# Chunk layout loads rebuilt as whole-height transfers, with start-up and last-gather scheduling adjusted

A Trainium2 kernel in raw Bass, reviewed for correctness before it was run.

## The reference

~~~python
import numpy as np
import jax
import jax.numpy as jnp
def _softmax(x, axis=-1):
    return jax.nn.softmax(x, axis=axis)
def _gelu(x):
    return jax.nn.gelu(x, approximate=True)
def _silu(x):
    return jax.nn.silu(x)
def _sigmoid(x):
    return jax.nn.sigmoid(x)
def _layernorm(x, axis=-1, eps=1e-05):
    m = jnp.mean(x, axis=axis, keepdims=True)
    v = jnp.var(x, axis=axis, keepdims=True)
    return (x - m) / jnp.sqrt(v + eps)
def _scatter_add(tgt, idx, src, axis=0):
    return tgt.at[idx].add(src)
def _segment_sum(src, seg, n):
    return jax.ops.segment_sum(src, seg, n)
kernel_name = 'mk_dlrm_tower_d1_rec_r8_53687d'
def setup_inputs(seed: int=0):
    np.random.seed(seed)
    _w = jnp.asarray
    def _rec_inputs():
        import jax
        import jax.numpy as jnp
        _tk = jax.random.key(seed)
        dense_ctx = jax.random.normal(jax.random.fold_in(_tk, 190), (512, 16), jnp.float32)
        ids = jnp.stack([jax.random.randint(jax.random.fold_in(_tk, 200 + f), (512,), 0, v, jnp.int32) for f, v in enumerate([12500, 12500, 1000, 12500, 1000, 125000, 12500, 1250, 1250, 12500, 1250, 125000, 12500, 1000, 1250, 1250, 1250, 12500, 12500, 125000, 125000, 1000, 12500, 12500, 1000, 1000, 1250, 125000, 1250, 1000, 1250, 1250, 1250, 1250, 1000, 125000, 1000, 1000, 125000])], axis=1)
        tbl_0 = 0.05 * jax.random.normal(jax.random.fold_in(_tk, 500 + 0), (12500, 16), jnp.float32)
        tbl_1 = 0.05 * jax.random.normal(jax.random.fold_in(_tk, 500 + 1), (12500, 16), jnp.float32)
        tbl_2 = 0.05 * jax.random.normal(jax.random.fold_in(_tk, 500 + 2), (1000, 16), jnp.float32)
        tbl_3 = 0.05 * jax.random.normal(jax.random.fold_in(_tk, 500 + 3), (12500, 16), jnp.float32)
        tbl_4 = 0.05 * jax.random.normal(jax.random.fold_in(_tk, 500 + 4), (1000, 16), jnp.float32)
        tbl_5 = 0.05 * jax.random.normal(jax.random.fold_in(_tk, 500 + 5), (125000, 16), jnp.float32)
        tbl_6 = 0.05 * jax.random.normal(jax.random.fold_in(_tk, 500 + 6), (12500, 16), jnp.float32)
        tbl_7 = 0.05 * jax.random.normal(jax.random.fold_in(_tk, 500 + 7), (1250, 16), jnp.float32)
        tbl_8 = 0.05 * jax.random.normal(jax.random.fold_in(_tk, 500 + 8), (1250, 16), jnp.float32)
        tbl_9 = 0.05 * jax.random.normal(jax.random.fold_in(_tk, 500 + 9), (12500, 16), jnp.float32)
        tbl_10 = 0.05 * jax.random.normal(jax.random.fold_in(_tk, 500 + 10), (1250, 16), jnp.float32)
        tbl_11 = 0.05 * jax.random.normal(jax.random.fold_in(_tk, 500 + 11), (125000, 16), jnp.float32)
        tbl_12 = 0.05 * jax.random.normal(jax.random.fold_in(_tk, 500 + 12), (12500, 16), jnp.float32)
        tbl_13 = 0.05 * jax.random.normal(jax.random.fold_in(_tk, 500 + 13), (1000, 16), jnp.float32)
        tbl_14 = 0.05 * jax.random.normal(jax.random.fold_in(_tk, 500 + 14), (1250, 16), jnp.float32)
        tbl_15 = 0.05 * jax.random.normal(jax.random.fold_in(_tk, 500 + 15), (1250, 16), jnp.float32)
        tbl_16 = 0.05 * jax.random.normal(jax.random.fold_in(_tk, 500 + 16), (1250, 16), jnp.float32)
        tbl_17 = 0.05 * jax.random.normal(jax.random.fold_in(_tk, 500 + 17), (12500, 16), jnp.float32)
        tbl_18 = 0.05 * jax.random.normal(jax.random.fold_in(_tk, 500 + 18), (12500, 16), jnp.float32)
        tbl_19 = 0.05 * jax.random.normal(jax.random.fold_in(_tk, 500 + 19), (125000, 16), jnp.float32)
        tbl_20 = 0.05 * jax.random.normal(jax.random.fold_in(_tk, 500 + 20), (125000, 16), jnp.float32)
        tbl_21 = 0.05 * jax.random.normal(jax.random.fold_in(_tk, 500 + 21), (1000, 16), jnp.float32)
        tbl_22 = 0.05 * jax.random.normal(jax.random.fold_in(_tk, 500 + 22), (12500, 16), jnp.float32)
        tbl_23 = 0.05 * jax.random.normal(jax.random.fold_in(_tk, 500 + 23), (12500, 16), jnp.float32)
        tbl_24 = 0.05 * jax.random.normal(jax.random.fold_in(_tk, 500 + 24), (1000, 16), jnp.float32)
        tbl_25 = 0.05 * jax.random.normal(jax.random.fold_in(_tk, 500 + 25), (1000, 16), jnp.float32)
        tbl_26 = 0.05 * jax.random.normal(jax.random.fold_in(_tk, 500 + 26), (1250, 16), jnp.float32)
        tbl_27 = 0.05 * jax.random.normal(jax.random.fold_in(_tk, 500 + 27), (125000, 16), jnp.float32)
        tbl_28 = 0.05 * jax.random.normal(jax.random.fold_in(_tk, 500 + 28), (1250, 16), jnp.float32)
        tbl_29 = 0.05 * jax.random.normal(jax.random.fold_in(_tk, 500 + 29), (1000, 16), jnp.float32)
        tbl_30 = 0.05 * jax.random.normal(jax.random.fold_in(_tk, 500 + 30), (1250, 16), jnp.float32)
        tbl_31 = 0.05 * jax.random.normal(jax.random.fold_in(_tk, 500 + 31), (1250, 16), jnp.float32)
        tbl_32 = 0.05 * jax.random.normal(jax.random.fold_in(_tk, 500 + 32), (1250, 16), jnp.float32)
        tbl_33 = 0.05 * jax.random.normal(jax.random.fold_in(_tk, 500 + 33), (1250, 16), jnp.float32)
        tbl_34 = 0.05 * jax.random.normal(jax.random.fold_in(_tk, 500 + 34), (1000, 16), jnp.float32)
        tbl_35 = 0.05 * jax.random.normal(jax.random.fold_in(_tk, 500 + 35), (125000, 16), jnp.float32)
        tbl_36 = 0.05 * jax.random.normal(jax.random.fold_in(_tk, 500 + 36), (1000, 16), jnp.float32)
        tbl_37 = 0.05 * jax.random.normal(jax.random.fold_in(_tk, 500 + 37), (1000, 16), jnp.float32)
        tbl_38 = 0.05 * jax.random.normal(jax.random.fold_in(_tk, 500 + 38), (125000, 16), jnp.float32)
        _rk = jax.random.fold_in(_tk, 7)
        W_top1 = 0.0693375 * jax.random.normal(jax.random.fold_in(_tk, 801), (208, 512), jnp.float32)
        W_top2 = 0.0441942 * jax.random.normal(jax.random.fold_in(_tk, 802), (512, 256), jnp.float32)
        W_top3 = 0.0625 * jax.random.normal(jax.random.fold_in(_tk, 803), (256, 1), jnp.float32)
        b_top1 = jnp.zeros((512,), jnp.float32)
        b_top2 = jnp.zeros((256,), jnp.float32)
        return (dense_ctx, ids, tbl_0, tbl_1, tbl_2, tbl_3, tbl_4, tbl_5, tbl_6, tbl_7, tbl_8, tbl_9, tbl_10, tbl_11, tbl_12, tbl_13, tbl_14, tbl_15, tbl_16, tbl_17, tbl_18, tbl_19, tbl_20, tbl_21, tbl_22, tbl_23, tbl_24, tbl_25, tbl_26, tbl_27, tbl_28, tbl_29, tbl_30, tbl_31, tbl_32, tbl_33, tbl_34, tbl_35, tbl_36, tbl_37, tbl_38, W_top1, b_top1, W_top2, b_top2, W_top3)
    dense_ctx, ids, tbl_0, tbl_1, tbl_2, tbl_3, tbl_4, tbl_5, tbl_6, tbl_7, tbl_8, tbl_9, tbl_10, tbl_11, tbl_12, tbl_13, tbl_14, tbl_15, tbl_16, tbl_17, tbl_18, tbl_19, tbl_20, tbl_21, tbl_22, tbl_23, tbl_24, tbl_25, tbl_26, tbl_27, tbl_28, tbl_29, tbl_30, tbl_31, tbl_32, tbl_33, tbl_34, tbl_35, tbl_36, tbl_37, tbl_38, W_top1, b_top1, W_top2, b_top2, W_top3 = _rec_inputs()
    def _L0_rec_setup():
        import jax, jax.numpy as jnp
        import numpy as np
        key = jax.random.key(seed)
        k1, k2, k3 = jax.random.split(key, 3)
        B, F0, D = (1024, 39, 16)
        L = 128
        hash_x = jax.random.normal(k1, (B, F0, D), dtype=jnp.float32)
        W0 = jax.random.normal(k2, (F0 * F0, L), dtype=jnp.float32) * 0.05
        W1 = jax.random.normal(k3, (F0 * (L // 2), L), dtype=jnp.float32) * 0.05
        return {'hash_x': hash_x, 'W0': W0, 'W1': W1}
    _L0_rec_all = _L0_rec_setup()
    _L0_rec_in = {k: v for k, v in _L0_rec_all.items() if k in ('W0', 'W1')}
    del _L0_rec_all
    return {'dense_ctx': dense_ctx, 'ids': ids, 'tbl_0': tbl_0, 'tbl_1': tbl_1, 'tbl_2': tbl_2, 'tbl_3': tbl_3, 'tbl_4': tbl_4, 'tbl_5': tbl_5, 'tbl_6': tbl_6, 'tbl_7': tbl_7, 'tbl_8': tbl_8, 'tbl_9': tbl_9, 'tbl_10': tbl_10, 'tbl_11': tbl_11, 'tbl_12': tbl_12, 'tbl_13': tbl_13, 'tbl_14': tbl_14, 'tbl_15': tbl_15, 'tbl_16': tbl_16, 'tbl_17': tbl_17, 'tbl_18': tbl_18, 'tbl_19': tbl_19, 'tbl_20': tbl_20, 'tbl_21': tbl_21, 'tbl_22': tbl_22, 'tbl_23': tbl_23, 'tbl_24': tbl_24, 'tbl_25': tbl_25, 'tbl_26': tbl_26, 'tbl_27': tbl_27, 'tbl_28': tbl_28, 'tbl_29': tbl_29, 'tbl_30': tbl_30, 'tbl_31': tbl_31, 'tbl_32': tbl_32, 'tbl_33': tbl_33, 'tbl_34': tbl_34, 'tbl_35': tbl_35, 'tbl_36': tbl_36, 'tbl_37': tbl_37, 'tbl_38': tbl_38, 'W_top1': W_top1, 'b_top1': b_top1, 'W_top2': W_top2, 'b_top2': b_top2, 'W_top3': W_top3, 'L0_rec_W0': _L0_rec_in['W0'], 'L0_rec_W1': _L0_rec_in['W1']}
def reference(dense_ctx, ids, tbl_0, tbl_1, tbl_2, tbl_3, tbl_4, tbl_5, tbl_6, tbl_7, tbl_8, tbl_9, tbl_10, tbl_11, tbl_12, tbl_13, tbl_14, tbl_15, tbl_16, tbl_17, tbl_18, tbl_19, tbl_20, tbl_21, tbl_22, tbl_23, tbl_24, tbl_25, tbl_26, tbl_27, tbl_28, tbl_29, tbl_30, tbl_31, tbl_32, tbl_33, tbl_34, tbl_35, tbl_36, tbl_37, tbl_38, W_top1, b_top1, W_top2, b_top2, W_top3, L0_rec_W0, L0_rec_W1):
    import jax
    import jax.numpy as jnp
    def _L0_rec_ref(hash_x, W0, W1):
        import jax, jax.numpy as jnp
        import numpy as np
        x0 = hash_x
        B, F0, D = x0.shape
        L = W0.shape[1]
        z0 = jnp.einsum('bid,bjd->bdij', x0, x0).reshape(B, D, F0 * F0)
        cur0 = jax.nn.relu(jnp.einsum('bdk,kl->bld', z0, W0))
        next_h, direct0 = jnp.split(cur0, 2, axis=1)
        Fk = next_h.shape[1]
        z1 = jnp.einsum('bid,bjd->bdij', x0, next_h).reshape(B, D, F0 * Fk)
        cur1 = jax.nn.relu(jnp.einsum('bdk,kl->bld', z1, W1))
        result = jnp.concatenate([direct0, cur1], axis=1)
        return jnp.sum(result, axis=-1)
    e = jnp.stack([tbl_0[ids[:, 0]], tbl_1[ids[:, 1]], tbl_2[ids[:, 2]], tbl_3[ids[:, 3]], tbl_4[ids[:, 4]], tbl_5[ids[:, 5]], tbl_6[ids[:, 6]], tbl_7[ids[:, 7]], tbl_8[ids[:, 8]], tbl_9[ids[:, 9]], tbl_10[ids[:, 10]], tbl_11[ids[:, 11]], tbl_12[ids[:, 12]], tbl_13[ids[:, 13]], tbl_14[ids[:, 14]], tbl_15[ids[:, 15]], tbl_16[ids[:, 16]], tbl_17[ids[:, 17]], tbl_18[ids[:, 18]], tbl_19[ids[:, 19]], tbl_20[ids[:, 20]], tbl_21[ids[:, 21]], tbl_22[ids[:, 22]], tbl_23[ids[:, 23]], tbl_24[ids[:, 24]], tbl_25[ids[:, 25]], tbl_26[ids[:, 26]], tbl_27[ids[:, 27]], tbl_28[ids[:, 28]], tbl_29[ids[:, 29]], tbl_30[ids[:, 30]], tbl_31[ids[:, 31]], tbl_32[ids[:, 32]], tbl_33[ids[:, 33]], tbl_34[ids[:, 34]], tbl_35[ids[:, 35]], tbl_36[ids[:, 36]], tbl_37[ids[:, 37]], tbl_38[ids[:, 38]]], axis=1)
    z = _L0_rec_ref(e, L0_rec_W0, L0_rec_W1)
    z = z.reshape(z.shape[0], -1)
    h = jnp.concatenate([z, dense_ctx], axis=1)
    h = jnp.maximum(h @ W_top1 + b_top1, 0.0)
    h = jnp.maximum(h @ W_top2 + b_top2, 0.0)
    y = h @ W_top3
    return y
_drawn_inputs = setup_inputs
def setup_inputs(seed=0):
    import zlib
    import numpy as np
    out = dict(_drawn_inputs(seed))
    spreads = {'b_top1': (0.0, 0.8), 'b_top2': (0.0, 0.457)}
    factors = {'tbl_0': 8.0,
     'tbl_1': 8.0,
     'tbl_2': 8.0,
     'tbl_3': 8.0,
     'tbl_4': 8.0,
     'tbl_5': 8.0,
     'tbl_6': 8.0,
     'tbl_7': 8.0,
     'tbl_8': 8.0,
     'tbl_9': 8.0,
     'tbl_10': 8.0,
     'tbl_11': 8.0,
     'tbl_12': 8.0,
     'tbl_13': 8.0,
     'tbl_14': 8.0,
     'tbl_15': 8.0,
     'tbl_16': 8.0,
     'tbl_17': 8.0,
     'tbl_18': 8.0,
     'tbl_19': 8.0,
     'tbl_20': 8.0,
     'tbl_21': 8.0,
     'tbl_22': 8.0,
     'tbl_23': 8.0,
     'tbl_24': 8.0,
     'tbl_25': 8.0,
     'tbl_26': 8.0,
     'tbl_27': 8.0,
     'tbl_28': 8.0,
     'tbl_29': 8.0,
     'tbl_30': 8.0,
     'tbl_31': 8.0,
     'tbl_32': 8.0,
     'tbl_33': 8.0,
     'tbl_34': 8.0,
     'tbl_35': 8.0,
     'tbl_36': 8.0,
     'tbl_37': 8.0,
     'tbl_38': 8.0,
     'L0_rec_W1': 8.0}
    for name, (base, spread) in spreads.items():
        noise = np.random.default_rng([zlib.crc32(name.encode()), seed]).standard_normal(out[name].shape)
        drawn = base * np.exp(spread * noise) if base else spread * noise
        out[name] = jnp.asarray(drawn.astype(out[name].dtype))
    for name, factor in factors.items():
        out[name] = (out[name] * factor).astype(out[name].dtype)
    return out
~~~

## The kernel before

This version passed the check below.

~~~python
from contextlib import ExitStack
import numpy as np
import concourse.bass as bass
from concourse import mybir
ALU = mybir.AluOpType
ACT = mybir.ActivationFunctionType
AX = mybir.AxisListType
F32 = mybir.dt.float32
F32R = mybir.dt.float32r
I32 = mybir.dt.int32
U32 = mybir.dt.uint32
P = 128
B = 512
F = 39
D = 16
HALF = 64
CB = 32
N = CB * D
CHUNKS = B // CB
SETS = 3
GP = SETS * F
SLOTS = -(-CB // SETS)
GW = SLOTS * D
SET_ROWS = [SLOTS, SLOTS, CB - 2 * SLOTS]
OFFSETS = F // 2 + 1
T0 = -(-OFFSETS // SETS)
T1 = -(-F // 2)
TILES = T0 + T1
LO = 64
XR = LO + F
DENSE = 16
M1, M2 = 512, 256
KINDS0 = "WWWW"
KINDS1 = "WVPWPVPVPVV"
GROUPS0 = [[t for t in (2 * g, 2 * g + 1) if t < T0] for g in range(len(KINDS0))]
GROUPS1 = [[T0 + 2 * g, T0 + 2 * g + 1] for g in range(len(KINDS1) - 2)] + [[TILES - 2], [TILES - 1]]
STEP = len(KINDS1) + len(KINDS0)
WIDE = 3
SPREADS = len(KINDS1) - WIDE
RING = 6
PAIRS = 3
SPREAD_AHEAD = 5
GATHER_AT = [0, 1, 2, 3, 4, 6, 8, 10, 11, 12, 13]
TURN = 4
EVICT1_AT = 2
EVICT0_AT = 5
REDUCE1_AT = 2
REDUCE0_AT = 6
HI_AT = 9
LO_AT = 8
MULT_AHEAD = 2
class Spot:
    def __init__(self, layer, chunk, parity, k, index, bases, before):
        self.layer, self.chunk, self.parity, self.k = layer, chunk, parity, k
        self.kind = (KINDS0, KINDS1)[layer][k]
        self.tiles = (GROUPS0, GROUPS1)[layer][k]
        self.last = k == len((KINDS0, KINDS1)[layer]) - 1
        self.ring = index % RING
        self.pair = index % PAIRS
        self.rows = GP if layer == 0 else P
        self.first = isinstance(chunk, int) and chunk == 0
        self.late = isinstance(chunk, int) and chunk >= CHUNKS - 2
        self.final = isinstance(chunk, int) and chunk == CHUNKS - 1
        self.bases, self.upto = bases, before
    def spreads(self):
        return self.chunk * SPREADS + self.k - WIDE + 1
    def count(self, kinds="WVP"):
        return sum(self.upto[x] for x in kinds) + sum(self.bases[x] for x in kinds)
def segment(groups, bases, start):
    seen, out = {"W": 0, "V": 0, "P": 0}, []
    for index, (layer, chunk, parity, k) in enumerate(groups, start):
        seen[(KINDS0, KINDS1)[layer][k]] += 1
        out.append(Spot(layer, chunk, parity, k, index, bases, dict(seen)))
    return out
def layer_groups(layer, chunk, parity):
    return [(layer, chunk, parity, k) for k in range(len((KINDS0, KINDS1)[layer]))]
def prologue():
    return segment(layer_groups(0, 0, 0) + layer_groups(0, 1, 1), {x: 0 for x in "WVP"}, 0)
def body(j):
    bases = {x: 2 * KINDS0.count(x) + j * (KINDS0 + KINDS1).count(x) for x in "WVP"}
    return segment(layer_groups(1, j, 0) + layer_groups(0, j + 2, 0)
                   + layer_groups(1, j + 1, 1) + layer_groups(0, j + 3, 1), bases, 2 * len(KINDS0))
def tail():
    bases = {x: 2 * KINDS0.count(x) + (CHUNKS - 2) * (KINDS0 + KINDS1).count(x) for x in "WVP"}
    return segment(layer_groups(1, CHUNKS - 2, 0) + layer_groups(1, CHUNKS - 1, 1), bases, 2 * len(KINDS0))
def head():
    return prologue() + body(0)[:TURN]
def turn(j):
    return body(j)[TURN:] + body(j + 2)[:TURN]
def rest():
    return tail()[TURN:]
def build(nc, ids, base, table, select, w0a, w0b, w1, wt1, bt1, wt2, bt2, wt3, dense, out):
    assert (2 * STEP) % RING == 0 and (2 * STEP) % PAIRS == 0
    with ExitStack() as ctx:
        def sb(name, shape, dt=F32):
            return ctx.enter_context(nc.sbuf_tensor(name, shape, dt))
        def sem(name):
            return ctx.enter_context(nc.semaphore(name))
        ids_sb = sb("ids_sb", [GP, CHUNKS * SLOTS], I32)
        base_sb = sb("base_sb", [GP, 1])
        rows_sb = sb("rows_sb", [GP, CHUNKS * SLOTS], U32)
        rows_now = sb("rows_now", [GP, 2, SLOTS], U32)
        found = sb("found", [GP, 2, GW])
        x_rows = nc.dram_tensor("x_rows", (2, 2 * F, N), F32, kind="Internal")
        x_three = sb("x_three", [GP, 2, N])
        x_turned = sb("x_turned", [GP, 2, T0, N])
        x_wide = sb("x_wide", [P, 2 * WIDE, N])
        x_parts = sb("x_parts", [XR, 2, N], F32R)
        select_sb = sb("select_sb", [XR, T1 - 2 * WIDE, P], F32R)
        w_sum = sb("w_sum", [P, TILES, P])
        w_hi = sb("w_hi", [P, TILES, P], F32R)
        w_lo = sb("w_lo", [P, TILES, P], F32R)
        z = sb("z", [P, RING, 2, N])
        staging = z[:, :, :, :].rearrange("p r a n -> p (r a n)")
        select_in = staging[0:XR, 0:(T1 - 2 * WIDE) * P]
        w0b_sb = staging[0:GP, TILES * P:(TILES + T0) * P].rearrange("p (t m) -> p t m", m=P)
        z_hi = sb("z_hi", [P, RING, 2, N], F32R)
        z_lo = sb("z_lo", [P, RING, 2, N], F32R)
        h = sb("h", [P, 2, N])
        direct = sb("direct", [HALF, N])
        cur1 = sb("cur1", [P, N])
        feat_a = sb("feat_a", [P, B])
        feat_b = sb("feat_b", [HALF + DENSE, B])
        wt1a_sb = sb("wt1a_sb", [P, M1])
        wt1b_sb = sb("wt1b_sb", [HALF + DENSE, M1])
        wt2_sb = sb("wt2_sb", [P, M1 // P, M2])
        wt3_sb = sb("wt3_sb", [P, M2 // P])
        bt1_sb = sb("bt1_sb", [P, M1 // P])
        bt2_sb = sb("bt2_sb", [P, M2 // P])
        y_sb = sb("y_sb", [1, B])
        spread = ctx.enter_context(nc.psum_tensor("spread", [P, PAIRS, 2, N], F32))
        acc0 = ctx.enter_context(nc.psum_tensor("acc0", [P, N], F32))
        acc1 = ctx.enter_context(nc.psum_tensor("acc1", [P, N], F32))
        hid1 = [z[:, m // 2, m % 2, :] for m in range(M1 // P)]
        hid2 = [z[:, 2, m, :] for m in range(M2 // P)]
        hid1_acc = [spread[:, m // 2, m % 2, :] for m in range(M1 // P)]
        hid2_acc = [spread[:, 2, m, :] for m in range(M2 // P)]
        ids_in = sem("ids_in")
        select_in_done = sem("select_in_done")
        w0_in = sem("w0_in")
        w1_in = sem("w1_in")
        mlp_in = sem("mlp_in")
        rows_ready = sem("rows_ready")
        rows_placed = sem("rows_placed")
        select_ready = sem("select_ready")
        wsum_ready = sem("wsum_ready")
        whi_ready = sem("whi_ready")
        wlo_ready = sem("wlo_ready")
        wlast_ready = sem("wlast_ready")
        gathered = [sem("gathered_even"), sem("gathered_odd")]
        gap_cleared = sem("gap_cleared")
        x_hi_done = sem("x_hi_done")
        x_lo_done = sem("x_lo_done")
        rows_out = [sem("rows_out_even"), sem("rows_out_odd")]
        x_in = [sem("x_even"), sem("x_odd")]
        x_wide_in = sem("x_wide_in")
        x_rest_in = [sem("x_rest_even"), sem("x_rest_odd")]
        spread_done = sem("spread_done")
        mult_done = sem("mult_done")
        hi_done = sem("hi_done")
        lo_done = {"V": sem("lo_done_vector"), "P": sem("lo_done_pool")}
        contracted = sem("contracted")
        h_ready = sem("h_ready")
        evicted = sem("evicted")
        reduced = sem("reduced")
        hid1_done = sem("hid1_done")
        hid1_relu = sem("hid1_relu")
        hid2_done = sem("hid2_done")
        hid2_relu = sem("hid2_relu")
        y_done = sem("y_done")
        y_ready = sem("y_ready")
        out_done = sem("out_done")
        n_rows, n_x, n_rest = SETS, 2 * SETS, SETS
        def dma_total(chunk, parity, per_chunk):
            return 8 * per_chunk * (chunk - parity) + 16 * per_chunk
        block = ctx.enter_context(nc.Block())
        @block.sync
        def _(sp):
            sp.dma_start(ids_sb[:, :], ids).then_inc(ids_in, 16)
            sp.dma_start(select_in, select).then_inc(select_in_done, 16)
            sp.dma_start(w_sum[:, T0:, :], w1).then_inc(w1_in, 16)
            for dst, src in ((wt1a_sb[:, :], wt1[HALF:HALF + P, :]),
                             (wt1b_sb[0:HALF, :], wt1[0:HALF, :]),
                             (wt1b_sb[HALF:, :], wt1[HALF + P:, :]),
                             (wt2_sb[:, :, :], wt2), (wt3_sb[:, :], wt3), (bt1_sb[:, :], bt1),
                             (bt2_sb[:, :], bt2), (feat_b[HALF:, :], dense)):
                sp.dma_start(dst, src).then_inc(mlp_in, 16)
            def lay_out(chunk, par):
                sp.wait_ge(gathered[par], dma_total(chunk, par, SLOTS))
                for s in range(SETS):
                    w = SET_ROWS[s] * D
                    sp.dma_start(x_rows[par, :, s * GW:s * GW + w].rearrange("(c f) n -> f c n", c=2),
                                 found[F * s:F * s + F, par, 0:w].unsqueeze(1).to_broadcast([F, 2, w])
                                 ).then_inc(rows_out[par], 16)
                sp.wait_ge(rows_out[par], dma_total(chunk, par, n_rows))
                def turned(tiles):
                    for a in range(SETS):
                        start = x_rows[par, SETS * tiles.start + a, 0:1]
                        yield (x_turned[F * a:F * a + F, par, tiles.start:tiles.stop, :],
                               bass.AP(start.tensor, start.offset, [[N, F], [SETS * N, len(tiles)], [1, N]]))
                for a in range(SETS):
                    sp.dma_start(x_three[F * a:F * a + F, par, :], x_rows[par, 0:F, :]).then_inc(x_in[par], 16)
                for dst, src in turned(range(0, 2)):
                    sp.dma_start(dst, src).then_inc(x_in[par], 16)
                for dst, src in turned(range(2, T0)):
                    sp.dma_start(dst, src).then_inc(x_rest_in[par], 16)
            def widen(par):
                for a in range(2):
                    start = x_rows[par, a, 0:1]
                    sp.dma_start(x_wide[HALF * a:HALF * a + HALF, :, :],
                                 bass.AP(start.tensor, start.offset, [[0, HALF], [2 * N, 2 * WIDE], [1, N]])
                                 ).then_inc(x_wide_in, 16)
            lay_out(0, 0)
            widen(0)
            lay_out(1, 1)
            with sp.Fori(0, CHUNKS - 3, 2) as j:
                for par in (0, 1):
                    sp.wait_ge(mult_done, 2 * len(KINDS0) + WIDE + (j + par) * STEP)
                    widen(1 - par)
                    lay_out(j + 2 + par, par)
            sp.wait_ge(mult_done, 2 * len(KINDS0) + WIDE + (CHUNKS - 2) * STEP)
            widen(1)
            sp.wait_ge(y_ready, 1)
            sp.dma_start(out, y_sb[:, :]).then_inc(out_done, 16)
            sp.wait_ge(out_done, 16)
        @block.gpsimd
        def _(pool):
            def place_rows(chunk, par):
                nc.gpsimd.tensor_copy(rows_now[:, par, :],
                                      rows_sb[:, bass.ds(chunk * SLOTS, SLOTS)]).then_inc(rows_placed, 1)
                pool.wait_ge(rows_placed, chunk + 1)
                pool.nop(nofuse=True)
            def gather(par, slots):
                for s in slots:
                    pool.indirect_dma_start(
                        out=found[:, par, s * D:s * D + D], out_offset=None, in_=table,
                        in_offset=bass.IndirectOffsetOnAxis(ap=rows_now[:, par, s:s + 1], axis=0)
                    ).then_inc(gathered[par], 16)
            def low_part(spot):
                r, n = spot.rows, len(spot.tiles)
                pool.wait_ge(hi_done, spot.count("VP"))
                nc.gpsimd.tensor_tensor(z_lo[0:r, spot.ring, 0:n], z[0:r, spot.ring, 0:n],
                                        z_hi[0:r, spot.ring, 0:n], ALU.subtract).then_inc(lo_done["P"], 1)
            pool.wait_ge(rows_ready, 1)
            place_rows(0, 0)
            gather(0, range(SLOTS))
            place_rows(1, 1)
            gather(1, range(SLOTS))
            pool.wait_ge(rows_out[0], dma_total(0, 0, n_rows))
            place_rows(2, 0)
            gather(0, range(SLOTS))
            with pool.Fori(0, CHUNKS - 5, 2) as j:
                for n, spot in enumerate(body(j)):
                    at, nxt = n % STEP, j + n // STEP + 3
                    par = 1 - n // STEP
                    if spot.kind == "P":
                        low_part(spot)
                    if at == 0:
                        pool.wait_ge(rows_out[par], dma_total(nxt - 2, par, n_rows))
                        place_rows(nxt, par)
                    gather(par, [s for s in range(SLOTS) if GATHER_AT[s] == at])
            for n, spot in enumerate(body(CHUNKS - 4) + tail()):
                if spot.kind == "P":
                    low_part(spot)
                if n == 0:
                    pool.wait_ge(rows_out[1], dma_total(CHUNKS - 3, 1, n_rows))
                    place_rows(CHUNKS - 1, 1)
                    gather(1, range(SLOTS))
        @block.scalar
        def _(act):
            act.dma_start(base_sb[:, :], base).then_inc(ids_in, 16)
            act.dma_start(w_sum[0:GP, 0:T0, :], w0a).then_inc(w0_in, 16)
            act.dma_start(w0b_sb[:, :, :], w0b).then_inc(w0_in, 16)
            act.wait_ge(select_in_done, 16)
            nc.scalar.activation(select_sb[:, :, :].rearrange("p t m -> p (t m)"), select_in,
                                 ACT.Copy).then_inc(select_ready, 1)
            act.wait_ge(wsum_ready, 1)
            nc.scalar.activation(w_hi[0:GP, 0:T0, :], w_sum[0:GP, 0:T0, :], ACT.Copy).then_inc(whi_ready, 1)
            act.wait_ge(w1_in, 16)
            nc.scalar.activation(w_hi[:, T0:, :], w_sum[:, T0:, :], ACT.Copy).then_inc(whi_ready, 1)
            def x_hi(chunk, par):
                act.wait_ge(x_in[par], dma_total(chunk, par, n_x))
                if not isinstance(chunk, int) or chunk >= 2:
                    act.wait_ge(spread_done, (chunk - 1) * SPREADS)
                nc.scalar.activation(x_parts[0:F, par, :], x_three[0:F, par, :],
                                     ACT.Copy).then_inc(x_hi_done, 1)
            def high_part(spot):
                act.wait_ge(mult_done, spot.count())
                r, n = spot.rows, len(spot.tiles)
                nc.scalar.activation(z_hi[0:r, spot.ring, 0:n], z[0:r, spot.ring, 0:n],
                                     ACT.Copy).then_inc(hi_done, 1)
            def evict0(chunk, par, groups_done, reduced_before):
                act.wait_ge(contracted, groups_done)
                nc.scalar.activation(h[0:HALF, par, :], acc0[0:HALF, :], ACT.Relu).then_inc(h_ready, 1)
                nc.scalar.activation(h[HALF:P, par, :], acc0[0:HALF, :], ACT.Relu).then_inc(h_ready, 1)
                if reduced_before is not None:
                    act.wait_ge(reduced, reduced_before)
                nc.scalar.activation(direct[:, :], acc0[HALF:P, :], ACT.Relu).then_inc(evicted, 1)
            def evict1(j, groups_done):
                act.wait_ge(contracted, groups_done)
                act.wait_ge(reduced, 2 * j + 1)
                nc.scalar.activation(cur1[:, :], acc1[:, :], ACT.Relu).then_inc(evicted, 1)
            def run(spots):
                for n, spot in enumerate(spots):
                    if spot.kind in "VP":
                        high_part(spot)
                    if spot.layer == 0:
                        continue
                    before = spot.count() - 1 - spot.k
                    if spot.k == HI_AT and not spot.late:
                        x_hi(spot.chunk + 2, spot.parity)
                    if spot.k == EVICT1_AT and not spot.first:
                        evict1(spot.chunk - 1, before if spot.final else before - len(KINDS0))
                    if spot.k == EVICT0_AT and not spot.final:
                        evict0(spot.chunk + 1, 1 - spot.parity, before, 2 * spot.chunk + 1)
            act.wait_ge(gap_cleared, 1)
            x_hi(0, 0)
            lead = len(prologue())
            run(head()[:2])
            x_hi(1, 1)
            run(head()[2:lead])
            evict0(0, 0, len(KINDS0), None)
            run(head()[lead:])
            with act.Fori(0, CHUNKS - 3, 2) as j:
                run(turn(j))
            run(rest())
            evict1(CHUNKS - 1, tail()[-1].count())
            act.wait_ge(mlp_in, 16 * 8)
            for m in range(M1 // P):
                act.wait_ge(hid1_done, M1 // P + m + 1)
                nc.scalar.activation(hid1[m], hid1_acc[m], ACT.Relu, bias=bt1_sb[:, m:m + 1]).then_inc(hid1_relu, 1)
            for m in range(M2 // P):
                act.wait_ge(hid2_done, m + 1)
                nc.scalar.activation(hid2[m], hid2_acc[m], ACT.Relu, bias=bt2_sb[:, m:m + 1]).then_inc(hid2_relu, 1)
            act.wait_ge(y_done, 1)
            nc.scalar.activation(y_sb[:, :], acc0[0:1, :], ACT.Copy).then_inc(y_ready, 1)
        @block.vector
        def _(dve):
            def x_lo(chunk, par):
                dve.wait_ge(x_hi_done, chunk + 1)
                nc.vector.tensor_tensor(x_parts[LO:XR, par, :], x_three[0:F, par, :],
                                        x_parts[0:F, par, :], ALU.subtract).then_inc(x_lo_done, 1)
            def multiply(spot, reuses=True):
                r, n = spot.rows, len(spot.tiles)
                if spot.k == 0 and spot.layer == 0:
                    dve.wait_ge(x_in[spot.parity], dma_total(spot.chunk, spot.parity, n_x))
                if spot.k == 1 and spot.layer == 0:
                    dve.wait_ge(x_rest_in[spot.parity], dma_total(spot.chunk, spot.parity, n_rest))
                if spot.k == 0 and spot.layer == 1:
                    dve.wait_ge(h_ready, 2 * spot.chunk + 2)
                    dve.wait_ge(x_wide_in, 32 * spot.chunk + 32)
                if reuses:
                    dve.wait_ge(contracted, spot.count() - RING)
                if spot.layer == 0:
                    of = x_turned[:, spot.parity, spot.tiles[0]:spot.tiles[-1] + 1, :]
                    by = x_three[:, spot.parity, :]
                elif spot.k < WIDE:
                    of, by = x_wide[:, 2 * spot.k:2 * spot.k + n, :], h[:, spot.parity, :]
                else:
                    dve.wait_ge(spread_done, spot.spreads())
                    of, by = spread[:, spot.pair, 0:n], h[:, spot.parity, :]
                nc.vector.tensor_tensor(z[0:r, spot.ring, 0:n], of, spread_rows(by, n),
                                        ALU.mult).then_inc(mult_done, 1)
            def spread_rows(ap, n):
                return ap.unsqueeze(1).to_broadcast([ap.shape[0], n, N])
            def low_part(spot):
                r, n = spot.rows, len(spot.tiles)
                dve.wait_ge(hi_done, spot.count("VP"))
                nc.vector.tensor_tensor(z_lo[0:r, spot.ring, 0:n], z[0:r, spot.ring, 0:n],
                                        z_hi[0:r, spot.ring, 0:n], ALU.subtract).then_inc(lo_done["V"], 1)
            def reduce0(chunk, item):
                dve.wait_ge(evicted, item)
                nc.vector.tensor_reduce(feat_b[0:HALF, bass.ds(chunk * CB, CB)],
                                        direct[:, :].rearrange("p (b d) -> p b d", d=D), AX.X,
                                        ALU.add).then_inc(reduced, 1)
            def reduce1(chunk, item):
                dve.wait_ge(evicted, item)
                nc.vector.tensor_reduce(feat_a[:, bass.ds(chunk * CB, CB)],
                                        cur1[:, :].rearrange("p (b d) -> p b d", d=D), AX.X,
                                        ALU.add).then_inc(reduced, 1)
            dve.wait_ge(ids_in, 32)
            nc.vector.tensor_scalar(rows_sb[:, :], ids_sb[:, :], base_sb[:, 0:1], None,
                                    ALU.add).then_inc(rows_ready, 1)
            nc.vector.memset(x_parts[LO // 2:LO, :, :].bitcast(F32), 0.0).then_inc(gap_cleared, 1)
            dve.wait_ge(w0_in, 32)
            nc.vector.tensor_tensor(w_sum[0:GP, 0:T0, :], w_sum[0:GP, 0:T0, :], w0b_sb[:, :, :],
                                    ALU.add).then_inc(wsum_ready, 1)
            for n, (r, t) in enumerate(((GP, slice(0, T0)), (P, slice(T0, TILES)))):
                dve.wait_ge(whi_ready, n + 1)
                nc.vector.tensor_tensor(w_lo[0:r, t, :], w_sum[0:r, t, :], w_hi[0:r, t, :],
                                        ALU.subtract).then_inc(wlo_ready, 1)
            dve.wait_ge(wlo_ready, 2)
            nc.vector.tensor_copy(w_hi[HALF:P, TILES - 1, :], w_lo[HALF:P, TILES - 1, :]).then_inc(wlast_ready, 1)
            def run(spots, after, n_before=None):
                for n, spot in enumerate(spots):
                    if n_before is not None and n_before + n + MULT_AHEAD == len(KINDS0):
                        x_lo(1, 1)
                    if n + MULT_AHEAD < len(spots + after):
                        multiply((spots + after)[n + MULT_AHEAD],
                                 reuses=n_before is None or n_before + n + MULT_AHEAD >= RING)
                    if spot.kind == "V":
                        low_part(spot)
                    if n_before is not None and n_before + n == len(prologue()):
                        reduce0(0, 1)
                    if spot.layer == 0:
                        continue
                    if spot.k == REDUCE1_AT and not spot.first:
                        reduce1(spot.chunk - 1, 2 * spot.chunk + 1)
                    if spot.k == REDUCE0_AT and not spot.final:
                        reduce0(spot.chunk + 1, 2 * spot.chunk + 2)
                    if spot.k == LO_AT and not spot.late:
                        x_lo(spot.chunk + 2, spot.parity)
            x_lo(0, 0)
            for n, spot in enumerate(head()[:MULT_AHEAD]):
                multiply(spot, reuses=False)
            run(head(), turn(0)[:MULT_AHEAD], 0)
            with dve.Fori(0, CHUNKS - 3, 2) as j:
                run(turn(j), turn(j + 2)[:MULT_AHEAD])
            run(rest(), [])
            reduce1(CHUNKS - 1, 2 * CHUNKS)
        @block.tensor
        def _(pe):
            def spread_x(spot, reuses=True):
                if spot.layer == 0 or spot.k < WIDE:
                    return
                if spot.k == WIDE:
                    pe.wait_ge(x_lo_done, spot.chunk + 1)
                if reuses:
                    pe.wait_ge(mult_done, spot.count() - PAIRS)
                for a, t in enumerate(spot.tiles):
                    last = nc.tensor.matmul(spread[:, spot.pair, a, :], select_sb[:, t - T0 - 2 * WIDE, :],
                                            x_parts[:, spot.parity, :], start=True, stop=True)
                last.then_inc(spread_done, 1)
            def contract(spot, reuses=True):
                r = spot.rows
                acc = acc1[:, :] if spot.layer else acc0[:, :]
                if spot.k == 0 and spot.layer == 0 and not reuses and spot.parity:
                    pe.wait_ge(evicted, 1)
                elif spot.k == 0 and reuses:
                    pe.wait_ge(evicted, 2 * spot.chunk + 1 if spot.layer else 2 * spot.chunk - 2)
                if spot.kind == "W":
                    pe.wait_ge(mult_done, spot.count())
                    passes = [(w_sum, z, a) for a in range(len(spot.tiles))]
                elif spot.tiles[0] == TILES - 1:
                    pe.wait_ge(hi_done, spot.count("VP"))
                    passes = [(w_hi, z_hi, 0), (w_hi, z_lo, 0)]
                else:
                    pe.wait_ge(hi_done, spot.count("VP"))
                    passes = [(w, z_hi, a) for a in range(len(spot.tiles)) for w in (w_hi, w_lo)]
                    passes += [(w_hi, z_lo, a) for a in range(len(spot.tiles))]
                for n, (w, of, a) in enumerate(passes):
                    if of is z_lo and a == 0:
                        pe.wait_ge(lo_done[spot.kind], spot.count(spot.kind))
                    last = nc.tensor.matmul(acc, w[0:r, spot.tiles[a], :], of[0:r, spot.ring, a, :],
                                            start=(spot.k == 0 and n == 0),
                                            stop=(spot.last and n == len(passes) - 1))
                last.then_inc(contracted, 1)
            pe.wait_ge(select_ready, 1)
            first, start = prologue(), body(0)
            for n, spot in enumerate(first[:SPREAD_AHEAD]):
                spread_x(spot, reuses=n >= PAIRS)
            pe.wait_ge(wlast_ready, 1)
            for n, spot in enumerate(first):
                spread_x((first + start)[n + SPREAD_AHEAD])
                contract(spot, reuses=False)
            with pe.Fori(0, CHUNKS - 3, 2) as j:
                spots, after = body(j), body(j + 2)
                for n, spot in enumerate(spots):
                    spread_x((spots + after)[n + SPREAD_AHEAD])
                    contract(spot)
            last = tail()
            for n, spot in enumerate(last):
                if n + SPREAD_AHEAD < len(last):
                    spread_x(last[n + SPREAD_AHEAD])
                contract(spot)
            pe.wait_ge(mlp_in, 16 * 8)
            early = B - CB
            for batch, so_far in ((slice(0, early), 2 * CHUNKS - 1), (slice(early, B), 2 * CHUNKS)):
                pe.wait_ge(reduced, so_far)
                for m in range(M1 // P):
                    cols = slice(m * P, m * P + P)
                    nc.tensor.matmul(hid1_acc[m][:, batch], wt1b_sb[:, cols], feat_b[:, batch],
                                     start=True, stop=False)
                    last = nc.tensor.matmul(hid1_acc[m][:, batch], wt1a_sb[:, cols], feat_a[:, batch],
                                            start=False, stop=True)
                    last.then_inc(hid1_done, 1)
            for m in range(M2 // P):
                for k in range(M1 // P):
                    if m == 0:
                        pe.wait_ge(hid1_relu, k + 1)
                    last = nc.tensor.matmul(hid2_acc[m], wt2_sb[:, k, m * P:m * P + P], hid1[k],
                                            start=(k == 0), stop=(k == M1 // P - 1))
                last.then_inc(hid2_done, 1)
            for k in range(M2 // P):
                pe.wait_ge(hid2_relu, k + 1)
                last = nc.tensor.matmul(acc0[0:1, :], wt3_sb[:, k:k + 1], hid2[k],
                                        start=(k == 0), stop=(k == M2 // P - 1))
            last.then_inc(y_done, 1)
def layout(inputs):
    ids = np.ascontiguousarray(inputs["ids"]).astype(np.int32)
    tables = [np.ascontiguousarray(inputs[f"tbl_{f}"]) for f in range(F)]
    by_set = np.zeros((SETS, F, CHUNKS, SLOTS), np.int32)
    for s in range(SETS):
        w = SET_ROWS[s]
        rows = ids.reshape(CHUNKS, CB, F)[:, s * SLOTS:s * SLOTS + w]
        by_set[s, :, :, 0:w] = rows.transpose(2, 0, 1)
    starts = np.cumsum([0] + [t.shape[0] for t in tables])[:F].astype(np.float32)
    w0 = np.asarray(inputs["L0_rec_W0"]).reshape(F, F, P)
    w0a, w0b = np.zeros((2, GP, T0, P), np.float32)
    select = np.zeros((XR, T1, P), np.float32)
    i = np.arange(F)
    for o in range(OFFSETS):
        t, a = divmod(o, SETS)
        j = (i + o) % F
        w0a[F * a + i, t] = w0[i, j]
        if o:
            w0b[F * a + i, t] = w0[j, i]
    w1 = np.zeros((T1 * 2, HALF, P), np.float32)
    w1[0:F] = np.asarray(inputs["L0_rec_W1"]).reshape(F, HALF, P)
    w1[F] = w1[F - 1]
    for n in range(T1 * 2):
        for part in (0, LO):
            select[part + min(n, F - 1), n // 2, HALF * (n % 2):HALF * (n % 2) + HALF] = 1.0
    return {
        "ids": by_set.reshape(GP, CHUNKS * SLOTS),
        "base": np.tile(starts, SETS).reshape(GP, 1),
        "table": np.concatenate(tables),
        "select": select[:, 2 * WIDE:].reshape(XR, (T1 - 2 * WIDE) * P),
        "w0a": w0a,
        "w0b": w0b,
        "w1": np.ascontiguousarray(w1.reshape(T1, P, P).transpose(1, 0, 2)),
        "wt1": np.asarray(inputs["W_top1"]),
        "bt1": np.ascontiguousarray(np.asarray(inputs["b_top1"]).reshape(M1 // P, P).T),
        "wt2": np.ascontiguousarray(np.asarray(inputs["W_top2"]).reshape(M1 // P, P, M2).transpose(1, 0, 2)),
        "bt2": np.ascontiguousarray(np.asarray(inputs["b_top2"]).reshape(M2 // P, P).T),
        "wt3": np.ascontiguousarray(np.asarray(inputs["W_top3"]).reshape(M2 // P, P).T),
        "dense": np.ascontiguousarray(np.asarray(inputs["dense_ctx"]).T),
    }
def kernel(**inputs):
    import concourse.bacc as bacc
    from concourse.bass_utils import run_bass_kernel_spmd
    nc = bacc.Bacc("TRN2", target_bir_lowering=False, num_devices=1)
    arrays, args = {}, []
    for name, a in layout(inputs).items():
        arrays[f"in_{name}_dram"] = a
        args.append(nc.dram_tensor(f"in_{name}_dram", a.shape, mybir.dt.from_np(a.dtype), kind="ExternalInput").ap())
    args.append(nc.dram_tensor("out_0_dram", (1, B), F32, kind="ExternalOutput").ap())
    build(nc, *args)
    got = run_bass_kernel_spmd(nc, [arrays], core_ids=[0]).results[0]["out_0_dram"]
    return got.reshape(B, 1)
~~~

## The change

The change rebuilds how each chunk's embedding rows reach `x_three` and `x_turned`. One transfer fills all 117 partitions of a tile, from a three-level DRAM pattern that walks the three sets and the 39 fields, in place of three 39-partition transfers per group. Tiles 0 and 1 and `x_three` still signal `x_in`, and the later tiles signal `x_rest_in`, with the per-chunk totals adjusted. At start-up chunk 1 is laid out before the first `widen`, and the last chunk's gathers are spread over the groups as they already are in the loop.

~~~diff
--- before.py
+++ after.py
@@ -169,9 +169,9 @@
         hid2_relu = sem("hid2_relu")
         y_done = sem("y_done")
         y_ready = sem("y_ready")
         out_done = sem("out_done")
-        n_rows, n_x, n_rest = SETS, 2 * SETS, SETS
+        n_rows, n_x, n_rest = SETS, 3, T0 - 2
         def dma_total(chunk, parity, per_chunk):
             return 8 * per_chunk * (chunk - parity) + 16 * per_chunk
         block = ctx.enter_context(nc.Block())
         @block.sync
@@ -192,28 +192,24 @@
                     sp.dma_start(x_rows[par, :, s * GW:s * GW + w].rearrange("(c f) n -> f c n", c=2),
                                  found[F * s:F * s + F, par, 0:w].unsqueeze(1).to_broadcast([F, 2, w])
                                  ).then_inc(rows_out[par], 16)
                 sp.wait_ge(rows_out[par], dma_total(chunk, par, n_rows))
-                def turned(tiles):
-                    for a in range(SETS):
-                        start = x_rows[par, SETS * tiles.start + a, 0:1]
-                        yield (x_turned[F * a:F * a + F, par, tiles.start:tiles.stop, :],
-                               bass.AP(start.tensor, start.offset, [[N, F], [SETS * N, len(tiles)], [1, N]]))
-                for a in range(SETS):
-                    sp.dma_start(x_three[F * a:F * a + F, par, :], x_rows[par, 0:F, :]).then_inc(x_in[par], 16)
-                for dst, src in turned(range(0, 2)):
-                    sp.dma_start(dst, src).then_inc(x_in[par], 16)
-                for dst, src in turned(range(2, T0)):
-                    sp.dma_start(dst, src).then_inc(x_rest_in[par], 16)
+                def rows(first, step):
+                    start = x_rows[par, first, 0:1]
+                    return bass.AP(start.tensor, start.offset, [[step * N, SETS], [N, F], [1, N]])
+                sp.dma_start(x_three[:, par, :], rows(0, 0)).then_inc(x_in[par], 16)
+                for t in range(T0):
+                    sp.dma_start(x_turned[:, par, t, :], rows(SETS * t, 1)
+                                 ).then_inc(x_in[par] if t < 2 else x_rest_in[par], 16)
             def widen(par):
                 for a in range(2):
                     start = x_rows[par, a, 0:1]
                     sp.dma_start(x_wide[HALF * a:HALF * a + HALF, :, :],
                                  bass.AP(start.tensor, start.offset, [[0, HALF], [2 * N, 2 * WIDE], [1, N]])
                                  ).then_inc(x_wide_in, 16)
             lay_out(0, 0)
+            lay_out(1, 1)
             widen(0)
-            lay_out(1, 1)
             with sp.Fori(0, CHUNKS - 3, 2) as j:
                 for par in (0, 1):
                     sp.wait_ge(mult_done, 2 * len(KINDS0) + WIDE + (j + par) * STEP)
                     widen(1 - par)
@@ -264,9 +260,10 @@
                     low_part(spot)
                 if n == 0:
                     pool.wait_ge(rows_out[1], dma_total(CHUNKS - 3, 1, n_rows))
                     place_rows(CHUNKS - 1, 1)
-                    gather(1, range(SLOTS))
+                if n < STEP:
+                    gather(1, [s for s in range(SLOTS) if GATHER_AT[s] == n])
         @block.scalar
         def _(act):
             act.dma_start(base_sb[:, :], base).then_inc(ids_in, 16)
             act.dma_start(w_sum[0:GP, 0:T0, :], w0a).then_inc(w0_in, 16)
~~~

## The check

The check is the build for the chip, then a run in the instruction-level simulator with its race detector on. The run must end, and the outputs must be finite and agree with the reference within bounds. The ways it can end:

A. it passes
B. a data race: two accesses to the same memory (SBUF, PSUM or DRAM) that nothing orders, a PSUM bank conflict among them
C. a semaphore race: a wait that different increments can meet, or an increment or clear that is not ordered with a wait and can change what the wait sees
D. deadlock or hang: instructions wait on each other for ever, whether the build finds the cycle, the simulator stops, or the run times out
E. NaN or inf turns up in an output or on the way
F. wrong values: finite, but they differ from the reference by more than the check allows
G. a read of memory that was never written or still holds another tile's data, or an access out of bounds
H. the build refuses the kernel: no space, an operand or instruction that the hardware rules do not allow, or a check of the builder such as low-precision accumulation
I. the chip stops the program with an error

## The review, before the run

**Transfer shapes (highest risk).** The destinations `x_three[:, par, :]` and `x_turned[:, par, t, :]` are [117, 512]. The source is `[[step * N, SETS], [N, F], [1, N]]`, that is [3, 39, 512].
- Both hold 59,904 elements in the same order, but the ranks differ. Every earlier `dma_start` here had equal shapes on both sides.
- If the builder insists on equal shapes, it refuses here.
- If it splits the SBUF side into 3 × 39, a later dim would step partitions. The Trainium skill's DMA page says such an SBUF pattern mis-addresses.
- As written, the SBUF side keeps its partitions in dim 0 alone, and only the DRAM side has the extra level. The same page describes DMAs whose two sides have their dims split differently, and it picks the engine count as the largest, up to 16, that divides the slowest dims of both sides. With 117 and 3 that gives 3 engines, which costs speed and not correctness.

**Index values.** `rows(0, 0)` repeats rows 0..38 three times, as the three old `x_three` copies did. `rows(SETS * t, 1)` gives partition 39a+f the row 3t+a+f, which matches offset o = 3t+a in `layout`. The largest row is 18+2+38 = 58, below 78. The source rows overlap, but no destination element is named twice.

**Counts.** Per chunk, `x_in[par]` gets 1+2 = 3 increments of 16, and `x_rest_in[par]` gets T0-2 = 5. These equal `n_x, n_rest = SETS, 3, T0 - 2` restricted to those two names. `dma_total` gives 48, 96, … and 80, 160, …, so every wait needs all transfers of its chunk. `x_hi` uses `n_x`, and `multiply` uses both names. Layer-0 group 0 reads tiles 0 and 1 after `x_in`. Group 1 waits for `x_rest_in` before tiles 2 to 6 are read.

**Reuse of x_rows, x_three, x_turned.** `lay_out(j + 2 + par, par)` follows `mult_done` ≥ 8+3+15(j+par).
- By then the layer-0 multiplies of chunk j+par have consumed both load semaphores, so later increments cannot meet the earlier waits.
- The wide multiplies have waited on `x_wide_in`, so `widen` has finished reading `x_rows[par]`.
- `x_lo` of that chunk precedes them on the vector engine.

**Start-up swap.** `lay_out(1, 1)` waits only for its own transfers on `rows_out[1]` and for chunk 1's gathers, which Pool issues before any wait on `rows_out`. `widen(0)` reads `x_rows[0]`, complete since the wait inside `lay_out(0, 0)`. The first overwrite of that half comes after `mult_done` ≥ 11, which needs `x_wide_in` ≥ 32. The loop's first `widen(1)` reads `x_rows[1]` after `lay_out(1, 1)`. There is no cycle and no race.

**Last gather.** Pool's loop has j = 0..10, so it places chunks up to 14. The straight part places chunk 15 at n == 0, after the wait on `rows_out[1]` for chunk 13.
- That wait protects both `found[:, 1]` and `rows_now[:, 1]`.
- `GATHER_AT` has 11 entries with maximum 13, all below STEP = 15, so all slots are issued once. `gathered[1]` ends at 8·11·16 = 1408, as `dma_total(15, 1, SLOTS)` asks.
- The last gather follows chunk 12's Pool low parts at n = 2, 4, 6, 8.
- `lay_out(15, 1)` comes after chunk 13's wide multiplies. `x_hi(15)` comes at chunk 13's group 9. Neither is needed for the earlier low parts, and this is the order of the steady loop.

**Unchanged.** PSUM pairs, accumulation flags, the z ring, the high/low split, weights and the MLP are untouched. All of `x_rows` is written before use: 11+11+10 slots of 16 make 512 columns, in both copies. Numerics are identical.

**Least trusted place:** the [117, 512] destination against the [3, 39, 512] source in `lay_out`. Nothing in the code shows that the builder accepts it. The element order and the deliberately flat SBUF side favour it.

Chances: A 68%, B 4%, C 2%, D 3%, E 1%, F 4%, G 2%, H 15%, I 1%.

Forecast: A.

## The result

The version passed the check.

## Which parts matter

Each of these was run through the same check:

- the change without its part at lines 173 to 173 (from `n_rows, n_x, n_rest = SETS, 2 * SETS, SETS`) of the kernel before: deadlocked ("DeadlockException: Deadlock detected! / simulate(): machine quiescent with 51 timeline(s) still parked — deadlock: /   core 0 I-101: parked on SemWait { wait: SyncWait { sync_type: semaphore, id: 125, ant_name: Some("mult_done"), wait_mode: sem_ge_reg, wait_value: None, wait_reg: Some("SP_tmp_98") }, receive_overhead_ns: 0 }")
- the change without its part at lines 196 to 206 (from `def turned(tiles):`) of the kernel before: failed with a semaphore race ("SemaphoreRace: Activation (I-501) waits for semaphore $119 x_even >= 48, which can be met by SP (I-68) (incremented it to 16), SP (I-69) (incremented it to 32), SP (I-70) (incremented it to 48) and also by SP (I-71) (incremented it to 64), SP (I-72) (incremented it to 80), SP (I-73) (incremented it to 96): on hardware the wait may pass after either.")
- the change without its part at lines 214 to 215 (from `widen(0)`) of the kernel before: passed the check

## Why

The version passes. Four parts changed; three were each left out in a run, and two of those runs failed. The two parts that the runs show to matter are the transfers and the totals that the waits are computed from.

**Transfers and totals belong together.** `lay_out` now issues one load into `x_three` and two into tiles 0 and 1 on `x_in[par]`, then T0 - 2 = 5 loads on `x_rest_in[par]`. The line `n_rows, n_x, n_rest = SETS, 3, T0 - 2` says the same. For chunk 0, `dma_total` gives 48 and 80, so each wait needs every load counted on that semaphore.

- **Old totals with the new loads.** The wait in `x_hi(0, 0)` becomes 16·6 = 96. In code order SP issues three `x_in[0]` increments in `lay_out(0, 0)`, then reaches its first loop wait, `mult_done` ≥ 8 + 3 = 11; the next increments of `x_in[0]` come after it, in `lay_out(2, 0)`. The scalar engine stops at 96 with only 48 arrived. The vector engine's `x_lo(0, 0)` stands before its first multiply and waits for `x_hi_done`. So no multiply runs, `mult_done` stays at 0, and SP never moves on. The run deadlocked with an SP wait on `mult_done` whose value is held in a register, which fits the loop wait.
- **New totals with the old loads.** Six loads stand against a wait of 48. The run reported `x_even >= 48`, which can be met by the first three increments or by the later three. A value of 48 on the even semaphore is chunk 0's total. The wait could pass before the three loads into `x_three` have landed.

A slip in `n_rest` alone, 3 against five loads, would let the vector engine's wait pass before all five have landed. That case was not run.

**Next chunk's increments.** Before `lay_out(j + 2 + par, par)`, SP waits for `mult_done` ≥ 2·4 + 3 + 15(j + par), the third wide multiply of chunk j + par. In the vector engine's order that comes after the chunk's layer-0 multiplies, which wait on both load semaphores, and after its `x_lo`, which waits for `x_hi`. Every wait for that chunk's totals has therefore passed. The readers of `x_three` and `x_turned` have finished, and `x_wide_in` shows that `widen` has read `x_rows[par]`.

**Indices and shapes.** `rows(0, 0)` repeats rows 0 to 38 for three sets. `rows(SETS * t, 1)` starts set a at row 3t + a, and the largest row is 58 of 78. The SBUF side is one flat dimension of 117 partitions and only the DRAM pattern has three levels. The pass shows that the builder accepts these differing ranks and that the element order is right.

**Start-up order.** The version with `widen(0)` still ahead of `lay_out(1, 1)` also passed, so the check does not need the swap. Both orders keep `widen(0)` after the wait on `rows_out[0]` and ahead of the loop's first overwrite of that half.

**Last gather.** `GATHER_AT` has eleven entries, at most 13, under `if n < STEP`, so chunk 15's eleven gathers are each issued once. `gathered[1]` ends at 1408, the total that `lay_out(15, 1)` waits for. The version without this part was not run, so whether it matters to the check is not settled.

No run shows whether any of the changes saves time.

## On a chip

The pass leaves open how fast the [117, 512] loads run: by the rule in the Trainium skill's page "DMA: Bandwidth & Descriptors", sides whose slowest dims are 117 and 3 share at most 3 engines, provided those dims reach the instruction as written. Whether a chip moves the flat 117-partition destination against the [3, 39, 512] source exactly as the simulator does rests on nothing shown.

## The review in hindsight

The forecast was right. The deciding step was the count: "Per chunk, `x_in[par]` gets 1+2 = 3 increments of 16, and `x_rest_in[par]` gets T0-2 = 5", matched to the new totals. The two failing runs show that this match is what the change stands on.

The start-up swap was correctly closed by following `x_rows[0]` to its first overwrite; the run with the old order passed as well. The gather total of 1408 also checks out.

The review named the differing ranks as the least trusted place and gave refusal 15%. That was fair, since no line of the code closed it; the pass did.

Two small flaws remain. The line of totals is quoted without its first name, `n_rows`, which makes `SETS, 3, T0 - 2` hard to match. On reuse, the review says that later increments cannot meet earlier waits, and draws this from the layer-0 multiplies. The scalar engine's own wait on `x_in` is covered through `x_hi_done` and `x_lo`; the review's last point on reuse names `x_lo`, but that chain is not spelled out.

## What to carry to other kernels

When several transfers are merged or split, recount the increments of every semaphore they signal and change the wait totals in the same edit. A total left too high deadlocked here, and a total left too low was a semaphore race, because different increments could meet the wait. When a load fills partitions from several source blocks, keep the SBUF side's partitions in its first dim and put the extra level on the DRAM side.
